# Two-layer graph network: spline convolution, then tensor-product convolution, with normalisation

A Trainium2 kernel in raw Bass, and a series of changes to it. Each change is traced through the code, then its result is given.

The kernel sums edge messages into `acc` for two graph layers and then normalises the nodes in `tensor_nodes`. Edges are handled in `B` = 125 groups of `U` = 5 units, each of `G` = 5 tiles of 128 edges, and the groups are repeated for as many window passes as `span_i` demands. The gpsimd queue gathers source rows by `idx`, the vector and scalar queues build operands in `SLOTS` = 3 rotating buffers, the tensor queue multiplies into PSUM, and the vector queue adds window results into `acc`. Within a layer the queues are ordered by counting semaphores, many of them started at `CREDIT` = 5 so that the first waits on a buffer pass. Each layer's edge work runs in a `Block` of its own, `tensor_nodes` in a third, and buffers in `keep` live through all of them.

## The inputs

The reference program's inputs, by name, type and shape:

~~~text
x: float32 [12500, 32]
src: int32 [400000]
dst: int32 [400000]
edge_attr_2: float32 [400000, 2]
edge_attr_3: float32 [400000, 3]
edge_weight: float32 [400000]
L0_gnn_weight: float32 [9, 32, 32]
L0_gnn_root_w: float32 [32, 32]
L0_gnn_root_b: float32 [32]
L1_gnn_w1: float32 [1, 64]
L1_gnn_b1: float32 [64]
L1_gnn_w2: float32 [64, 384]
L1_gnn_b2: float32 [384]
~~~

## The kernel

This version passes the check below. Parts that the changes do not touch are left out, as marked.

~~~python
from contextlib import ExitStack
import concourse.bass as bass
from concourse import mybir
ALU = mybir.AluOpType
ACT = mybir.ActivationFunctionType
F32 = mybir.dt.float32
I32 = mybir.dt.int32
AX_X = mybir.AxisListType.X
P = 128
N = 12500
E = 400000
C = 32
T = E // P
G = 5
U = 5
B = T // (G * U)
TPP = 25
PL = T // TPP
WINDOW = 64
NP, NJ = 125, 100
TW = 6
HID = 64
R = 384
MUL = 8
ROW = 96
EPS = 1e-5
SLOTS = 3
CREDIT = U
SLOT = [u % SLOTS for u in range(U)]
AGO = [u - max(w for w in range(u - U, u) if SLOT[w % U] == SLOT[u]) for u in range(U)]
def back(g, u, k):
    return (g, u - k) if u >= k else (g - 1, u - k + U)
def place(g, u):
    return (g, u) if u < U else (g + 1, u - U)
def done(g, u):
    return g * U + (u + 1)
def freed(g, u):
    return g * U + (u - AGO[u] + 1 + CREDIT)
def filled(g, u, each):
    same = [w for w in range(U) if SLOT[w] == SLOT[u]]
    return g * (len(same) * each) + (same.index(u) + 1) * each
def build_program(nc, x, src, dst, edge_attr_2, edge_attr_3, edge_weight, weight0, root_w, root_b,
                  w1, b1, w2, b2, out):
    spans_dram = nc.dram_tensor("spans_dram", (PL, TW), F32).ap()
    table_dram = nc.dram_tensor("table_dram", (N, ROW), F32).ap()
    with ExitStack() as whole:
        def sbuf(name, shape, dtype=F32, scope=whole):
            return scope.enter_context(nc.sbuf_tensor(name, shape, dtype))
        keep = {
# ... lines 50 to 52 left out
            "nodes": sbuf("nodes", [P, NJ * C]),
            "ident": sbuf("ident", [P, P]),
            "iota": sbuf("iota", [P, WINDOW]),
            "window": sbuf("window", [P, WINDOW]),
            "level": sbuf("level", [48, C]),
            "share": sbuf("share", [48, 1]),
            "base_f": sbuf("base_f", [P, B * TW]),
            "base_now": sbuf("base_now", [1, B * TW]),
            "base_i": sbuf("base_i", [1, B * U], I32),
            "span_i": sbuf("span_i", [1, 1], I32),
            "idx": [sbuf("idx_a", [P, 3, G], I32), sbuf("idx_b", [P, 2, G], I32)],
        }
        spline_layer(nc, keep, x, src, dst, edge_attr_2, edge_attr_3, weight0, root_w, root_b, spans_dram, table_dram)
        tensor_edges(nc, keep, src, table_dram, edge_weight, w1, b1, w2, b2)
        tensor_nodes(nc, keep, out)
ROWSPLIT = ((0, 112), (112, NP))
EDGES = G * P
def unit_edges(array, i, u0, n):
    part = array[bass.ds(i * (U * EDGES) + u0 * EDGES, n * EDGES)]
    return part.rearrange("(u p j) -> p u j", u=n, j=G)
def unit_vectors(array, i, n):
    part = array[bass.ds(i * (U * EDGES), U * EDGES)]
    return part.rearrange("(u p j) c -> p u (j c)", u=U, j=G)
def load_passes(eng, keep):
    return eng.value_load(keep["span_i"][0:1, 0:1], min_val=0, max_val=N - 1) // WINDOW + 1
def start_passes(dve, keep, step, steps):
    dve.tensor_scalar(keep["window"][:, :], keep["iota"][:, :], -float(WINDOW), None, ALU.add)
    dve.tensor_scalar(keep["base_now"][:, :], keep["base_f"][0:1, :], -float(WINDOW), None, ALU.add).then_inc(step, 1)
    dve.wait_ge(step, steps + 1)
    return steps + 1
def next_pass(dve, keep, step, before):
    dve.tensor_scalar(keep["window"][:, :], keep["window"][:, :], float(WINDOW), None, ALU.add)
    dve.tensor_scalar(keep["base_now"][:, :], keep["base_now"][:, :], float(WINDOW), None, ALU.add).then_inc(step, 1)
    dve.wait_ge(step, before + 1)
    dve.tensor_scalar(keep["base_i"][:, :].rearrange("o (b u) -> o b u", u=U),
                      keep["base_now"][:, :].rearrange("o (b w) -> o b w", w=TW)[:, :, 0:U], float(N), None, ALU.min).then_inc(step, 1)
    dve.wait_ge(step, before + 2)
def load_offsets(nc, keep, first, n=U):
    row = keep["base_i"][0:1, bass.ds(first, n)]
    _, values = nc.values_load_multi_w_load_instructions(row, engines=(mybir.EngineType.DVE,), min_val=0, max_val=N,
                                                         skip_runtime_bounds_check_because="first destinations are node numbers, and clamped to N")
    return values
def load_indices(sp, src, idx, idx_landed, half, i):
    u0, n = ((0, 3), (3, 2))[half]
    sp.dma_start(idx[half][:, :, :], unit_edges(src, i, u0, n)).then_inc(idx_landed[half], 16)
def gather_unit(pool, table, idx, rows, width, u, gathers_begun, rows_landed):
    pool.sem_inc(gathers_begun, 1)
    for j in range(G):
        pool.indirect_dma_start(out=rows[u][:, j, 0:width], out_offset=None, in_=table,
                                in_offset=bass.IndirectOffsetOnAxis(ap=idx[u // 3][:, u % 3, j:j + 1], axis=0)
                                ).then_inc(rows_landed[u], 16)
PARTS = ((0, 10), (10, 20), (30, 20), (50, 20), (70, 20), (90, 10))
CHUNKS = len(PARTS)
Q = max(q for _, q in PARTS)
def part_of(nodes, n):
    q0, q = PARTS[n]
    return nodes[0:NP, q0 * C:(q0 + q) * C].rearrange("p (q c) -> p q c", c=C)
def variance(dve, square, var, link):
    link(dve.tensor_reduce(var, square, AX_X, ALU.add))
    return dve.tensor_scalar(var, var, 1.0 / C, EPS, ALU.mult, ALU.add)
def scale(dve, part, var, approx, half, link):
    link(dve.reciprocal(approx, approx))
    link(dve.tensor_tensor(half, approx, var, ALU.mult))
    link(dve.scalar_tensor_tensor(out=half, in0=half, scalar=-0.5, in1=approx, op0=ALU.mult, op1=ALU.mult))
    link(dve.scalar_tensor_tensor(out=var, in0=half, scalar=1.5, in1=approx, op0=ALU.add, op1=ALU.mult))
    return dve.tensor_tensor(part, part, var.unsqueeze(2).to_broadcast(list(part.shape)), ALU.mult)
def spline_layer(nc, keep, x, src, dst, edge_attr_2, edge_attr_3, weight0, root_w, root_b, spans_dram, table_dram):
    acc, rel_t, rho_t, nodes, ident, base_f, idx = (keep[k] for k in ("acc", "rel_t", "rho_t", "nodes", "ident", "base_f", "idx"))
    K = 9 * C
    CH = K // 3
    UG = U * G
    STEPS = 11
    HALF = 6400
    with ExitStack() as ctx:
        def sbuf(name, shape, dtype=F32):
            return ctx.enter_context(nc.sbuf_tensor(name, shape, dtype))
        def psum(name, shape):
            return ctx.enter_context(nc.psum_tensor(name, shape, F32))
        def ring(name, shape, dtype=F32, n=SLOTS):
            return [sbuf(f"{name}{k}", shape, dtype) for k in range(n)]
        def sem(name):
            return ctx.enter_context(nc.semaphore(name))
# ... lines 135 to 146 left out
        table = sbuf("table", [NP, NJ * ROW])
        dst_i = table[0:PL, 0:TPP * P].bitcast(I32)
        span5, spans, widest = sbuf("span5", [PL, U]), sbuf("spans", [PL, TW]), sbuf("widest", [1, 1])
        rw, rws = sbuf("rw", [P, P]), sbuf("rws", [P, P])
# ... lines 151 to 165 left out
        window_ps = own_ps[:, 0:WINDOW]
        basis = [own_ps[:, WINDOW + n * 9 * G:WINDOW + (n + 1) * 9 * G].rearrange("e (t k) -> e t k", k=9) for n in range(SLOTS)]
        dst_landed, nodes_landed, rw_landed, bias_landed = sem("dst_landed"), sem("nodes_landed"), sem("rw_landed"), sem("bias_landed")
        ident_made, zeroed, spans_ready, spans_stored = sem("ident_made"), sem("zeroed"), sem("spans_ready"), sem("spans_stored")
        base_landed, span_ready, step, prep = sem("base_landed"), sem("span_ready"), sem("l0_step"), sem("prep")
        rw_turned, rw_ready, x_turned, x_copied = sem("rw_turned"), sem("rw_ready"), sem("x_turned"), sem("x_copied")
        root_ready, root_used = sem("root_ready"), sem("root_used")
        wk_landed, wk_ready = sem("wk_landed"), sem("wk_ready")
        idx_landed = [sem("l0_idx_a_landed"), sem("l0_idx_b_landed")]
        gathers_begun, window_ready, stream_landed, drained = sem("l0_gathers_begun"), sem("l0_window_ready"), sem("stream_landed"), sem("drained")
        rows_landed = [sem(f"l0_rows_landed{n}") for n in range(U)]
        basis_ready, spread_ready, hot_ready, near_ready = sem("basis_ready"), sem("spread_ready"), sem("l0_hot_ready"), sem("near_ready")
        summed, sums_ready, msg_ready, added = sem("summed"), sem("sums_ready"), sem("l0_msg_ready"), sem("l0_added")
        flat_ready, folded, folds_begun = sem("flat_ready"), sem("folded"), sem("folds_begun")
        agg_turned, agg_used, centred, squared = sem("agg_turned"), sem("agg_used"), sem("centred"), sem("squared")
        var_ready, root_taken, normal, table_ready = sem("var_ready"), sem("root_taken"), sem("normal"), sem("table_ready")
        table_stored, adds_done, normal_step = sem("table_stored"), sem("adds_done"), sem("normal_step")
        acc_zeroed = sem("acc_zeroed")
        block = ctx.enter_context(nc.Block())
        GROUPS = [(n, min(4, (NJ - n) // 4)) for n in range(0, NJ, 16)]
        @block.sync
        def _(sp):
            for h in range(2):
                load_indices(sp, src, idx, idx_landed, h, 0)
            by_batch = dst.rearrange("(p f) -> p f", p=PL)
            by_node = x.rearrange("(p j) c -> p (j c)", p=NP)
            for lo, hi in ROWSPLIT:
                sp.dma_start(dst_i[lo:hi, :], by_batch[lo:hi, :]).then_inc(dst_landed, 16)
            sp.wait_ge(zeroed, 1)
            for q in range(4):
                sp.dma_start(rws[q * C:(q + 1) * C, q * C:(q + 1) * C], root_w).then_inc(rw_landed, 16)
            sp.dma_start(bias[:, :, :], root_b.rearrange("(o p c) -> o p c", o=1, p=1).to_broadcast([1, 4, C])).then_inc(bias_landed, 16)
            for lo, hi in ROWSPLIT:
                sp.dma_start(nodes[lo:hi, :], by_node[lo:hi, :]).then_inc(nodes_landed, 16)
            for c in range(3):
                sp.dma_start(wk[0:CH, c, 0:C], weight0[3 * c:3 * c + 3].rearrange("k i o -> (k i) o")).then_inc(wk_landed, 16)
            def load_streams(i):
                sp.dma_start(dst_s[:, :, :], unit_edges(dst, i, 0, U)).then_inc(stream_landed, 16)
                sp.dma_start(pos_s[:, :, :], unit_vectors(edge_attr_2, i, 2)).then_inc(stream_landed, 16)
                sp.dma_start(vec_s[:, :, :], unit_vectors(edge_attr_3, i, 3)).then_inc(stream_landed, 16)
            load_streams(0)
            sp.wait_ge(spans_ready, 1)
            sp.dma_start(spans_dram, spans[:, :]).then_inc(spans_stored, 16)
            sp.wait_ge(spans_stored, 16)
            sp.dma_start(base_f[:, :], spans_dram.rearrange("(o b) w -> o (b w)", o=1).to_broadcast([P, B * TW])).then_inc(base_landed, 16)
            sp.wait_ge(span_ready, 1)
            passes = load_passes(sp, keep)
            with sp.Fori(0, passes) as p:
                def body(i, after):
                    g = p * B + i
                    for h, (u0, u1) in enumerate(((0, 3), (3, U))):
                        for u in range(u0, u1):
                            sp.wait_ge(rows_landed[u], g * (16 * G) + 16 * G)
                        load_indices(sp, src, idx, idx_landed, h, after)
                with sp.Fori(0, B - 1) as i:
                    body(i, i + 1)
                body(B - 1, 0)
            for h in range(2):
                sp.wait_ge(idx_landed[h], passes * (B * 16) + 16)
            sp.wait_ge(stream_landed, passes * (B * 48) + 48)
            for u in range(U):
                sp.wait_ge(rows_landed[u], passes * (B * 16 * G) + 16 * G)
            sp.sem_inc(drained, 1)
            by_node = table_dram.rearrange("(p j) w -> p (j w)", p=NP)
            for n, (q0, q) in enumerate(PARTS):
                cols = slice(q0 * ROW, (q0 + q) * ROW)
                sp.wait_ge(table_ready, n + 1)
                for lo, hi in ROWSPLIT:
                    sp.dma_start(by_node[lo:hi, cols], table[lo:hi, cols]).then_inc(table_stored, 16)
            sp.wait_ge(table_stored, 32 * CHUNKS)
        @block.gpsimd
        def _(pool):
            pool.memset(ident[:, :], 0.0).then_inc(ident_made, 1)
            pool.wait_ge(ident_made, 1)
            pool.affine_select(out=ident[:, :], in_=ident[:, :], compare_op=ALU.not_equal, fill=1.0, base=0,
                               pattern=[[-1, P]], channel_multiplier=1).then_inc(ident_made, 1)
            pool.iota(keep["iota"][:, :], [[1, WINDOW]], base=0, channel_multiplier=0,
                      allow_small_or_imprecise_dtypes=True).then_inc(ident_made, 1)
            for u in range(U):
                if u in (0, 3):
                    pool.wait_ge(idx_landed[u // 3], 16)
                gather_unit(pool, x, idx, rows, C, u, gathers_begun, rows_landed)
            pool.wait_ge(span_ready, 1)
            passes = load_passes(pool, keep)
            with pool.Fori(0, passes) as p:
                with pool.Fori(0, B) as i:
                    g = p * B + i
                    for u in range(U):
                        pool.wait_ge(spread_ready, done(g, u))
                        if u in (0, 3):
                            pool.wait_ge(idx_landed[u // 3], g * 16 + 32)
                        gather_unit(pool, x, idx, rows, C, u, gathers_begun, rows_landed)
        @block.vector
        def _(dve):
            steps = [0]
            def link(ins):
                steps[0] += 1
                ins.then_inc(step, 1)
                dve.wait_ge(step, steps[0])
            dve.memset(rws[:, :], 0.0)
            link(dve.memset(wk[:, :, :], 0.0))
            dve.memset(wk[CH:CH + 1, 2, C:C + 1], 1.0).then_inc(wk_ready, 1)
            dve.sem_inc(zeroed, 1)
            dve.memset(ones[:, :], 1.0).then_inc(rw_ready, 1)
            for n in range(SLOTS):
# ... lines 271 to 274 left out
            blocks = rw[:, :].rearrange("p (q c) -> p q c", c=C)
            link(dve.tensor_tensor(rw[:, :], x_ps[0][:, 0:P], ident[:, :], ALU.add))
            link(dve.tensor_reduce(mid_r[:, :], blocks, AX_X, ALU.add))
            link(dve.tensor_scalar(mid_r[:, :], mid_r[:, :], 1.0 / C, None, ALU.mult))
            dve.tensor_tensor(blocks, blocks, mid_r[:, :].unsqueeze(2).to_broadcast([P, 4, C]), ALU.subtract).then_inc(rw_ready, 1)
            dve.wait_ge(bias_landed, 16)
            link(dve.tensor_reduce(mid_b[:, :], bias[:, 0, :], AX_X, ALU.add))
            link(dve.tensor_scalar(mid_b[:, :], mid_b[:, :], 1.0 / C, None, ALU.mult))
            dve.tensor_tensor(bias[:, :, :], bias[:, :, :], mid_b[:, :].unsqueeze(2).to_broadcast([1, 4, C]), ALU.subtract).then_inc(rw_ready, 1)
            dve.wait_ge(dst_landed, 32)
# ... lines 285 to 303 left out
                def chain(ins, k):
                    ins.then_inc(prep, 1)
                    dve.wait_ge(prep, g * STEPS + k)
# ... lines 307 to 323 left out
                def chain(ins, k):
                    ins.then_inc(prep, 1)
                    dve.wait_ge(prep, g * STEPS + k)
# ... lines 327 to 336 left out
            def build(g, i, u):
# ... lines 338 to 346 left out
                dve.wait_ge(basis_ready, done(g, u))
                dve.wait_ge(rows_landed[u], g * (16 * G) + 16 * G)
                dve.tensor_tensor(spread[s][:, :, 0:K].rearrange("e t (k c) -> e t k c", c=C),
                                  basis[s].unsqueeze(3).to_broadcast([P, G, 9, C]),
                                  rows[u][:, :, :].unsqueeze(2).to_broadcast([P, G, 9, C]), ALU.mult).then_inc(spread_ready, 1)
            def add(g, u, offset):
                dve.wait_ge(msg_ready, g + 2)
                dve.wait_ge(added, g * U + (u + CREDIT))
                at = acc[0:C + 1, bass.ds(offset, WINDOW)]
                dve.tensor_tensor(at, at, msg_ps[0:C + 1, u * WINDOW:(u + 1) * WINDOW], ALU.add).then_inc(added, 1)
# ... lines 357 to 359 left out
            LAG = 2
# ... lines 361 to 393 left out
            def link_n(ins):
                linked[0] += 1
                ins.then_inc(normal_step, 1)
                dve.wait_ge(normal_step, linked[0])
# ... lines 398 to 420 left out
        def _(pe):
            pe.wait_ge(ident_made, 2)
            pe.wait_ge(rw_landed, 64)
            pe.transpose(x_ps[0][:, 0:P], rws[:, :], ident[:, :]).then_inc(rw_turned, 1)
            pe.wait_ge(nodes_landed, 32)
            pe.wait_ge(rw_ready, 3)
# ... lines 427 to 450 left out
            def sum_edges(g, u):
                s = SLOT[u]
                pe.wait_ge(hot_ready, done(g, u))
                pe.wait_ge(spread_ready, done(g, u))
                pe.wait_ge(flat_ready, freed(g, u))
                for j in range(G):
                    last = pe.matmul(sums_ps[s][0:WINDOW, 0:K + 1], hot[s][:, j, :], spread[s][:, j, :], start=(j == 0), stop=(j == G - 1))
                last.then_inc(summed, 1)
            def fold(g, u):
                pe.wait_ge(flat_ready, done(g, u) + CREDIT)
                pe.wait_ge(sums_ready, freed(g, u))
                pe.sem_inc(folds_begun, 1)
                for c in range(3):
                    last = pe.transpose(fold_ps[SLOT[u]][0:CH + 1, c, :], flat[SLOT[u]][:, c * CH:c * CH + CH + 1], ident[0:WINDOW, 0:WINDOW])
                last.then_inc(folded, 1)
            def weigh(g):
                pe.wait_ge(sums_ready, done(g, U - 1) + CREDIT)
                pe.wait_ge(added, g * U + CREDIT)
                for c in range(3):
                    m = CH + (c == 2)
                    last = pe.matmul(msg_ps[0:C + 1, 0:U * WINDOW], wk[0:m, c, :], sums[0:m, c, :], start=(c == 0), stop=(c == 2))
                last.then_inc(msg_ready, 1)
            with pe.Fori(0, passes) as p:
# ... lines 474 to 489 left out
                body(B - 1, False, True)
            pe.wait_ge(added, passes * (B * U) + CREDIT)
            pe.sem_inc(adds_done, 1)
            for n, (q0, qn) in enumerate(PARTS):
# ... lines 494 to 502 left out
        def _(act):
            act.wait_ge(ident_made, 2)
            act.activation(acc[0:C + 1, HALF:], ident[0:C + 1, 64:65].to_broadcast([C + 1, 12800 - HALF]), ACT.Copy).then_inc(acc_zeroed, 1)
            for m in range(len(GROUPS) + 1):
                if m < len(GROUPS):
# ... lines 508 to 512 left out
                if m >= 1:
                    j0, steps = GROUPS[m - 1]
                    act.wait_ge(root_ready, m)
                    act.activation(nodes[0:NP, j0 * C:j0 * C + steps * P], root_ps[(m - 1) % 2][0:NP, 0:steps * P], ACT.Copy).then_inc(root_used, 1)
            act.sem_inc(flat_ready, CREDIT)
            act.sem_inc(sums_ready, CREDIT)
            act.wait_ge(span_ready, 1)
            passes = load_passes(act, keep)
            def load_streams(g, after):
                act.wait_ge(prep, g * STEPS + STEPS)
                act.dma_start(dst_s[:, :, :], unit_edges(dst, after, 0, U)).then_inc(stream_landed, 16)
                act.dma_start(pos_s[:, :, :], unit_vectors(edge_attr_2, after, 2)).then_inc(stream_landed, 16)
                act.dma_start(vec_s[:, :, :], unit_vectors(edge_attr_3, after, 3)).then_inc(stream_landed, 16)
            def lengths(g):
                act.wait_ge(prep, g * STEPS + 2)
                act.activation(near[:, :], length[:, :], ACT.Sqrt).then_inc(near_ready, 1)
            with act.Fori(0, passes) as p:
                lengths(p * B)
                def flatten(g, u):
                    act.wait_ge(summed, done(g, u) + CREDIT)
                    act.wait_ge(folded, freed(g, u))
                    act.activation(flat[SLOT[u]][:, :], sums_ps[SLOT[u]][0:WINDOW, 0:K + 1], ACT.Copy).then_inc(flat_ready, 1)
                def collect(g, u):
                    act.wait_ge(folded, done(g, u) + CREDIT)
                    act.wait_ge(msg_ready, g + 1)
                    act.activation(sums[:, :, u * WINDOW:(u + 1) * WINDOW], fold_ps[SLOT[u]][0:CH + 1, :, :], ACT.Copy).then_inc(sums_ready, 1)
# ... lines 539 to 573 left out
def tensor_edges(nc, keep, src, table_dram, edge_weight, w1, b1, w2, b2):
# ... lines 575 to 577 left out
    RA = 16 * 16
    OUTS = 16 + 3 * MUL
    I17 = 17
    HALF = 16 * I17
    X, Y = 3, G - 3
    with ExitStack() as ctx:
        def sbuf(name, shape, dtype=F32):
            return ctx.enter_context(nc.sbuf_tensor(name, shape, dtype))
        def ring(name, shape, dtype=F32):
            return [sbuf(f"{name}{n}", shape, dtype) for n in range(SLOTS)]
        def psum(name, shape):
            return ctx.enter_context(nc.psum_tensor(name, shape, F32))
        def sem(name):
            return ctx.enter_context(nc.semaphore(name))
        rows = [sbuf(f"rows1_{n}", [P, G, ROW]) for n in range(U)]
        dist_ab = sbuf("dist_ab", [P, 3 * G * P])
        DIST = ((0, 3), (3, U))
        dist = [dist_ab[HID * h:HID * (h + 1), (u - DIST[h][0]) * G * P:(u - DIST[h][0] + 1) * G * P] for u, h in enumerate((0, 0, 0, 1, 1))]
        hidden = ring("hidden", [P, G * P])
        hot = ring("hot1", [P, G, WINDOW])
        rho5 = ring("rho5", [P, G, 5])
        one = sbuf("one", [P, 1])
        red = ring("red", [P, 2 * 16])
        along = sbuf("along", [P, G, MUL])
        prods = ring("prods", [P, G, OUTS, I17])
        w2p = sbuf("w2p", [P, R])
        w2raw = sbuf("w2raw", [HID + 1, R])
        dots, turn_a, turn_b = [sbuf(name, [P, G, 3, MUL]) for name in ("dots", "turn_a", "turn_b")]
        w1c, b1c = sbuf("w1c", [P, 1]), sbuf("b1c", [P, 1])
        radial = [psum("radial_x", [P, X, 512]), psum("radial_y", [P, Y, 512])]
        sums_ps = [psum(f"sums1_ps{n}", [P, 512]) for n in range(SLOTS)]
        TURN = 320
        gathers_begun = sem("l1_gathers_begun")
        step, w_landed, w_zero, w_ready = sem("l1_step"), sem("w_landed"), sem("w_zero"), sem("w_ready")
        rows_landed = [sem(f"l1_rows_landed{n}") for n in range(U)]
        idx_landed, indices_done = [sem("l1_idx_a_landed"), sem("l1_idx_b_landed")], sem("l1_indices_done")
        dists_done = sem("dists_done")
        dist_landed, acc_clear = [sem("dist_a_landed"), sem("dist_b_landed")], sem("acc_clear")
        level_step = sem("level_step")
        hidden_ready, hot_ready, rho_ready = sem("hidden_ready"), sem("l1_hot_ready"), sem("rho_ready")
        window_ready, apart_ready = sem("l1_window_ready"), sem("apart_ready")
        dots_ready, turns_ready, inputs_ready = sem("dots_ready"), sem("turns_ready"), sem("inputs_ready")
        radial_ready = [sem("radial_x_ready"), sem("radial_y_ready")]
        prods_ready = [sem("prods_x_ready"), sem("prods_y_ready")]
        along_ready, full_ready, summed, red_ready = sem("along_ready"), sem("full_ready"), sem("l1_summed"), sem("red_ready")
# ... lines 623 to 631 left out
        def _(sp):
            for h in range(2):
                sp.sem_inc(idx_landed[h], 16)
            for h in range(2):
                load_dist(sp, 0, h)
            sp.dma_start(w2raw[0:HID, :], w2).then_inc(w_landed, 16)
            sp.dma_start(w2raw[HID:HID + 1, :], b2.rearrange("(o r) -> o r", o=1)).then_inc(w_landed, 16)
            for h in range(2):
                sp.dma_start(w1c[HID * h:HID * (h + 1), :], w1.rearrange("o h -> h o")).then_inc(w_landed, 16)
                sp.dma_start(b1c[HID * h:HID * (h + 1), :], b1.rearrange("(h o) -> h o", o=1)).then_inc(w_landed, 16)
            passes = load_passes(sp, keep)
            with sp.Fori(0, passes) as p:
                def body(i, after):
                    g = p * B + i
                    for h, (u0, u1) in enumerate(DIST):
                        for u in range(u0, u1):
                            sp.wait_ge(rows_landed[u], (g + 1) * (16 * G))
                        load_indices(sp, src, idx, idx_landed, h, after)
                with sp.Fori(0, B - 1) as i:
                    body(i, i + 1)
                body(B - 1, 0)
            for h in range(2):
                sp.wait_ge(idx_landed[h], passes * (B * 16) + 16)
            sp.sem_inc(indices_done, 1)
        @block.gpsimd
        def _(pool):
            pool.sem_inc(prods_ready[1], CREDIT)
            passes = load_passes(pool, keep)
            with pool.Fori(0, passes) as p:
                with pool.Fori(0, B) as i:
                    g = p * B + i
                    for u in range(U):
                        pool.wait_ge(prods_ready[1], g * U + (u - U + 1 + CREDIT))
                        if u in (0, 3):
                            pool.wait_ge(idx_landed[u // 3], (g + 1) * 16)
                        gather_unit(pool, table_dram, idx, rows, ROW, u, gathers_begun, rows_landed)
        @block.scalar
        def _(act):
            act.activation(acc[0:48, 6400:], ident[0:48, 64:65].to_broadcast([48, 6400]), ACT.Copy).then_inc(acc_clear, 1)
            act.wait_ge(w_landed, 96)
            act.sem_inc(hidden_ready, CREDIT)
            passes = load_passes(act, keep)
            with act.Fori(0, passes) as p:
                act.wait_ge(window_ready, p + 2)
                def body(i, after):
                    g = p * B + i
                    for u in range(U):
                        s = SLOT[u]
                        tiles = bass.ds(i * (U * G) + u * G, G)
                        act.wait_ge(full_ready, freed(g, u))
                        act.activation(rho5[s][:, :, 0:3], rho_t[:, tiles, :], ACT.Copy)
                        act.activation(rho5[s][:, :, 3:5], rho_t[:, tiles, 0:2], ACT.Copy).then_inc(rho_ready, 1)
                        h = 0 if u < DIST[0][1] else 1
                        act.wait_ge(dist_landed[h], (g + 1) * 16)
                        act.wait_ge(radial_ready[1], freed(g, u))
                        act.activation(hidden[s][0:HID, :].rearrange("h (j p) -> h j p", p=P), dist[u].rearrange("h (p j) -> h j p", j=G), ACT.Relu, bias=b1c[HID * h:HID * (h + 1), 0:1],
                                       scale=w1c[HID * h:HID * (h + 1), 0:1]
                                       ).then_inc(hidden_ready, 1)
                        act.wait_ge(summed, freed(g, u))
                        for j in range(G):
                            last = act.activation(hot[s][:, j, :], keep["window"][:, :], ACT.Abs,
                                                  bias=rel_t[:, bass.ds(i * (U * G) + (u * G + j), 1)], scale=-1.0)
                        last.then_inc(apart_ready, 1)
                        act.wait_ge(apart_ready, done(g, u))
                        act.activation(hot[s][:, :, :], hot[s][:, :, :], ACT.Relu, bias=one[:, 0:1], scale=-1.0).then_inc(hot_ready, 1)
                        if u + 1 in (DIST[0][1], DIST[1][1]):
                            act.wait_ge(hidden_ready, done(g, u) + CREDIT)
                            load_dist(act, after, h)
                with act.Fori(0, B - 1) as i:
                    body(i, i + 1)
                body(B - 1, 0)
            for h in range(2):
                act.wait_ge(dist_landed[h], passes * (B * 16) + 16)
            act.sem_inc(dists_done, 1)
        @block.tensor
        def _(pe):
            pe.wait_ge(w_ready, 1)
            pe.sem_inc(radial_ready[1], CREDIT)
            passes = load_passes(pe, keep)
            def radials(g, u):
                s = SLOT[u]
                pe.wait_ge(hidden_ready, done(g, u) + CREDIT)
                for h, (j0, tiles) in enumerate(((0, X), (X, Y))):
                    pe.wait_ge(prods_ready[h], g * U + (u + CREDIT))
                    for j in range(tiles):
                        last = pe.matmul(radial[h][:, j, 0:R], hidden[s][:, (j0 + j) * P:(j0 + j + 1) * P], w2p[:, :],
                                         start=True, stop=True)
                    last.then_inc(radial_ready[h], 1)
            def sum_edges(g, u):
                s = SLOT[u]
                pe.wait_ge(full_ready, done(g, u) + CREDIT)
                pe.wait_ge(hot_ready, done(g, u))
                pe.wait_ge(added, freed(g, u))
                for j in range(G):
                    for k in range(2):
                        last = pe.matmul(sums_ps[s][k * WINDOW:(k + 1) * WINDOW, 0:HALF], hot[s][:, j, :],
                                         prods[s][:, j, MUL + 16 * k:MUL + 16 * (k + 1), :].rearrange("e o i -> e (o i)"),
                                         start=(j == 0), stop=(j == G - 1))
                last.then_inc(summed, 1)
            def turn(g, u):
                s = SLOT[u]
                pe.wait_ge(red_ready, done(g, u))
                for k in range(2):
                    last = pe.matmul(sums_ps[s][k * 32:(k + 1) * 32, TURN:TURN + WINDOW], red[s][:, :], ident[:, k * WINDOW:(k + 1) * WINDOW],
                                     start=True, stop=True)
                last.then_inc(turned, 1)
            with pe.Fori(0, passes) as p:
                radials(p * B, 0)
                def body(i, first, last):
                    g = p * B + i
                    for u in range(U):
                        if u + 1 < U:
                            radials(g, u + 1)
                        elif not last:
                            radials(g + 1, 0)
                        sum_edges(g, u)
                        if u >= 1 or not first:
                            turn(*back(g, u, 1))
                    if last:
                        turn(g, U - 1)
                body(0, True, False)
                with pe.Fori(1, B - 1) as i:
                    body(i, False, False)
                body(B - 1, False, True)
        @block.vector
        def _(dve):
            for n in range(SLOTS):
                dve.memset(hidden[n][HID:P, :], 0.0).then_inc(w_zero, 1)
            dve.memset(w2p[:, :], 0.0).then_inc(w_zero, 1)
            dve.memset(one[:, :], 1.0).then_inc(window_ready, 1)
            dve.wait_ge(w_zero, SLOTS + 1)
            for n in range(SLOTS):
                dve.memset(hidden[n][HID:HID + 1, :], 1.0)
                dve.memset(red[n][:, :], 0.0)
                dve.memset(prods[n][:, :, MUL:2 * MUL, 16:I17], 0.0)
            dve.wait_ge(w_landed, 96)
            used = ident[0:48, 0:64].rearrange("k (h w) -> k h w", w=32)[:, :, 0:16]
            dve.tensor_reduce(keep["share"][:, :], used, mybir.AxisListType.XY, ALU.add).then_inc(level_step, 1)
            dve.wait_ge(level_step, 1)
            dve.tensor_scalar(keep["share"][:, :], keep["share"][:, :], -1.0 / C, None, ALU.mult).then_inc(level_step, 1)
            dve.wait_ge(level_step, 2)
            dve.tensor_scalar(keep["level"][:, :].rearrange("k (h w) -> k h w", w=16), used, keep["share"][:, 0:1], None, ALU.add)
            K = HID + 1
            mul2 = lambda lo: w2raw[:, lo:lo + 64].rearrange("h (u v) -> h u v", v=MUL)
            r11 = w2raw[:, 192:R].rearrange("h (u v k) -> h u v k", v=MUL, k=3)
            pa = w2p[0:K, 0:RA].rearrange("h (o i) -> h o i", i=16)
            pb = w2p[0:K, RA:R].rearrange("h (o i) -> h o i", i=16)
            dve.tensor_scalar(pa[:, MUL:16, 0:MUL], mul2(0), c00, None, ALU.mult)
            dve.tensor_scalar(pa[:, MUL:16, MUL:16], mul2(64), c01, None, ALU.mult)
            dve.tensor_scalar(pa[:, 0:MUL, 0:MUL], mul2(128), c10, None, ALU.mult)
            dve.tensor_scalar(pa[:, 0:MUL, MUL:16], r11[:, :, :, 2], k2, None, ALU.mult)
            dve.tensor_scalar(pb[:, :, MUL:16], r11[:, :, :, 1], k1, None, ALU.mult)
            dve.tensor_scalar(pb[:, :, 0:MUL], r11[:, :, :, 2], -k2 / 3.0, None, ALU.mult).then_inc(w_zero, 1)
            dve.wait_ge(w_zero, SLOTS + 2)
            dve.scalar_tensor_tensor(out=pb[:, :, 0:MUL], in0=r11[:, :, :, 0], scalar=k0, in1=pb[:, :, 0:MUL], op0=ALU.mult,
                                     op1=ALU.add).then_inc(w_ready, 1)
            dve.sem_inc(added, CREDIT)
            dve.sem_inc(prods_ready[0], CREDIT)
            dve.sem_inc(full_ready, CREDIT)
            dve.sem_inc(summed, CREDIT)
            steps = start_passes(dve, keep, step, 0)
            passes = load_passes(dve, keep)
            VEC = [P, G, 3, MUL]
            def inputs_a(g, i, u):
                s = SLOT[u]
                tiles = bass.ds(i * (U * G) + u * G, G)
                comp = rows[u][:, :, :].rearrange("e t (k w) -> e t k w", w=16)
                dve.wait_ge(rho_ready, done(g, u))
                dve.wait_ge(rows_landed[u], (g + 1) * (16 * G))
                dve.tensor_tensor(dots[:, :, :, :], comp[:, :, 1:4, 0:MUL], rho5[s][:, :, 0:3].unsqueeze(3).to_broadcast(VEC), ALU.mult
                                  ).then_inc(dots_ready, 1)
# ... lines 803 to 805 left out
            def inputs_b(g, u):
# ... lines 807 to 811 left out
                dve.tensor_tensor(comp[:, :, 1:4, MUL:16], turn_a[:, :, :, :], turn_b[:, :, :, :], ALU.subtract).then_inc(inputs_ready, 1)
            def products(g, u, h, first_of=None):
                s = SLOT[u]
                j0, tiles = ((0, X), (X, Y))[h]
                if h == 0:
                    dve.wait_ge(inputs_ready, done(g, u))
                    dve.wait_ge(summed, freed(g, u))
                dve.wait_ge(radial_ready[h], done(g, u) + (CREDIT if h else 0))
                comp = rows[u][:, j0:j0 + tiles, :].rearrange("e t (k w) -> e t k w", w=16)
                ra = radial[h][:, :, 0:RA].rearrange("e t (o i) -> e t o i", i=16)
# ... lines 822 to 829 left out
            def reduce_along(g, u):
                for h in range(2):
                    dve.wait_ge(prods_ready[h], done(g, u) + CREDIT)
                dve.tensor_reduce(along[:, :, :], prods[SLOT[u]][:, :, 0:MUL, 0:16], AX_X, ALU.add).then_inc(along_ready, 1)
            def spread_along(g, u):
# ... lines 835 to 840 left out
            def reduce_sums(g, u):
                s = SLOT[u]
                dve.wait_ge(summed, done(g, u) + CREDIT)
                dve.tensor_reduce(red[s][:, 0:16], sums_ps[s][:, 0:HALF].rearrange("w (o i) -> w o i", i=I17), AX_X, ALU.add
                                  ).then_inc(red_ready, 1)
            def add(g, u, offset):
                dve.wait_ge(turned, done(g, u))
                dve.wait_ge(added, g * U + (u + CREDIT))
                at = acc[0:48, bass.ds(offset, WINDOW)]
                dve.tensor_tensor(at, at, sums_ps[SLOT[u]][0:48, TURN:TURN + WINDOW], ALU.add).then_inc(added, 1)
# ... lines 851 to 886 left out
def tensor_nodes(nc, keep, out):
    acc, nodes, level = keep["acc"], keep["nodes"], keep["level"]
    with ExitStack() as ctx:
        def ring(name, shape):
            return [ctx.enter_context(nc.sbuf_tensor(f"{name}{k}", shape, F32)) for k in range(2)]
        def sem(name):
            return ctx.enter_context(nc.semaphore(name))
        agg_ps = [ctx.enter_context(nc.psum_tensor(f"agg1_ps{n}", [P, 2, 512], F32)) for n in range(2)]
# ... lines 895 to 899 left out
        def _(pe):
            for n, (q0, qn) in enumerate(PARTS):
                if n >= 2:
                    pe.wait_ge(centred, n - 1)
                for q in range(qn):
                    h, at = q // (qn // 2), (q % (qn // 2)) * C
                    j = q0 + q
                    last = pe.matmul(agg_ps[n % 2][0:NP, h, at:at + C], acc[0:48, j:j + NJ * (NP - 1) + 1:NJ], level[:, :],
                                     start=True, stop=True)
                last.then_inc(turned, 1)
        @block.vector
        def _(dve):
            steps = [0]
            def link(ins):
                steps[0] += 1
                ins.then_inc(step, 1)
                dve.wait_ge(step, steps[0])
            for n in range(CHUNKS + 2):
                if n < CHUNKS:
                    q = PARTS[n][1]
                    agg = agg_ps[n % 2][0:NP, :, 0:(q // 2) * C].rearrange("p h (q c) -> p h q c", c=C)
                    part = part_of(nodes, n).rearrange("p (h q) c -> p h q c", h=2)
                    dve.wait_ge(turned, n + 1)
                    dve.tensor_tensor(part, part, agg, ALU.add).then_inc(centred, 1)
                if 1 <= n <= CHUNKS:
                    b, q = (n - 1) % 2, PARTS[n - 1][1]
                    if n >= 3:
                        dve.wait_ge(result, n - 2)
                    dve.wait_ge(squared, n)
                    variance(dve, sq[b][:, 0:q, :], var[b][:, 0:q], link).then_inc(var_ready, 1)
                if n >= 2:
                    b, q = n % 2, PARTS[n - 2][1]
                    dve.wait_ge(root_taken, n - 1)
                    scale(dve, part_of(nodes, n - 2), var[b][:, 0:q], rootv[b][:, 0:q], mean[b][:, 0:q], link).then_inc(result, 1)
        @block.scalar
        def _(act):
            for n in range(CHUNKS + 1):
                if n < CHUNKS:
                    act.wait_ge(centred, n + 1)
                    act.activation(sq[n % 2][:, 0:PARTS[n][1], :], part_of(nodes, n), ACT.Square).then_inc(squared, 1)
                if n >= 1:
                    b, q = (n - 1) % 2, PARTS[n - 1][1]
                    act.wait_ge(var_ready, n)
                    act.activation(rootv[b][:, 0:q], var[b][:, 0:q], ACT.Sqrt).then_inc(root_taken, 1)
        @block.sync
        def _(sp):
            by_node = out.rearrange("(p j) c -> p (j c)", p=NP)
            for n, (q0, q) in enumerate(PARTS):
                cols = slice(q0 * C, (q0 + q) * C)
                sp.wait_ge(result, n + 1)
                for lo, hi in ROWSPLIT:
                    sp.dma_start(by_node[lo:hi, cols], nodes[lo:hi, cols]).then_inc(stored, 16)
            sp.wait_ge(stored, 32 * CHUNKS)
_INS = ["x", "src", "dst", "edge_attr_2", "edge_attr_3", "edge_weight", "L0_gnn_weight", "L0_gnn_root_w", "L0_gnn_root_b",
        "L1_gnn_w1", "L1_gnn_b1", "L1_gnn_w2", "L1_gnn_b2"]
def kernel(**inputs):
# ... lines 956 to 961 left out
    for name in _INS:
        a = _np.ascontiguousarray(inputs[name])
        arrays[f"in_{name}"] = a
        args.append(nc.dram_tensor(f"in_{name}", a.shape, _mybir.dt.from_np(a.dtype), kind="ExternalInput").ap())
    result = nc.dram_tensor("out", (N, C), _mybir.dt.float32, kind="ExternalOutput").ap()
# ... lines 967 to 970 left out
~~~

## The check

Each version is built for the chip and then run in the instruction-level simulator with its race detector on. The run must end, and the outputs must be finite and agree with the reference within bounds. A version can fail by a data race (a PSUM bank conflict among them), a semaphore race, a deadlock, NaN or inf, wrong values, a read of memory that it has not written, or a refusal by the build. The simulator fills memory that was never written with NaN and refuses most reads of bytes that still belong to an earlier tile.

## Change 1, to the kernel above

~~~diff
--- before.py
+++ after.py
@@ -61,6 +61,7 @@
             "base_i": sbuf("base_i", [1, B * U], I32),
             "span_i": sbuf("span_i", [1, 1], I32),
             "idx": [sbuf("idx_a", [P, 3, G], I32), sbuf("idx_b", [P, 2, G], I32)],
+            "spacer": sbuf("spacer", [P, U * G]),
         }
         spline_layer(nc, keep, x, src, dst, edge_attr_2, edge_attr_3, weight0, root_w, root_b, spans_dram, table_dram)
         tensor_edges(nc, keep, src, table_dram, edge_weight, w1, b1, w2, b2)
@@ -95,12 +96,15 @@
 def load_indices(sp, src, idx, idx_landed, half, i):
     u0, n = ((0, 3), (3, 2))[half]
     sp.dma_start(idx[half][:, :, :], unit_edges(src, i, u0, n)).then_inc(idx_landed[half], 16)
-def gather_unit(pool, table, idx, rows, width, u, gathers_begun, rows_landed):
+def gather_unit(pool, table, idx, rows, width, u, spacer, spaced, before, gathers_begun, rows_landed):
+    pool.wait_ge(spaced, before + 1)
     pool.sem_inc(gathers_begun, 1)
     for j in range(G):
         pool.indirect_dma_start(out=rows[u][:, j, 0:width], out_offset=None, in_=table,
                                 in_offset=bass.IndirectOffsetOnAxis(ap=idx[u // 3][:, u % 3, j:j + 1], axis=0)
                                 ).then_inc(rows_landed[u], 16)
+        last = pool.memset(spacer[:, u * G + j:u * G + j + 1], 0.0)
+    last.then_inc(spaced, 1)
 PARTS = ((0, 10), (10, 20), (30, 20), (50, 20), (70, 20), (90, 10))
 CHUNKS = len(PARTS)
 Q = max(q for _, q in PARTS)
@@ -172,6 +176,7 @@
         root_ready, root_used = sem("root_ready"), sem("root_used")
         wk_landed, wk_ready = sem("wk_landed"), sem("wk_ready")
         idx_landed = [sem("l0_idx_a_landed"), sem("l0_idx_b_landed")]
+        spaced = sem("l0_spaced")
         gathers_begun, window_ready, stream_landed, drained = sem("l0_gathers_begun"), sem("l0_window_ready"), sem("stream_landed"), sem("drained")
         rows_landed = [sem(f"l0_rows_landed{n}") for n in range(U)]
         basis_ready, spread_ready, hot_ready, near_ready = sem("basis_ready"), sem("spread_ready"), sem("l0_hot_ready"), sem("near_ready")
@@ -241,10 +246,11 @@
                                pattern=[[-1, P]], channel_multiplier=1).then_inc(ident_made, 1)
             pool.iota(keep["iota"][:, :], [[1, WINDOW]], base=0, channel_multiplier=0,
                       allow_small_or_imprecise_dtypes=True).then_inc(ident_made, 1)
+            pool.sem_inc(spaced, CREDIT)
             for u in range(U):
                 if u in (0, 3):
                     pool.wait_ge(idx_landed[u // 3], 16)
-                gather_unit(pool, x, idx, rows, C, u, gathers_begun, rows_landed)
+                gather_unit(pool, x, idx, rows, C, u, keep["spacer"], spaced, u, gathers_begun, rows_landed)
             pool.wait_ge(span_ready, 1)
             passes = load_passes(pool, keep)
             with pool.Fori(0, passes) as p:
@@ -254,7 +260,7 @@
                         pool.wait_ge(spread_ready, done(g, u))
                         if u in (0, 3):
                             pool.wait_ge(idx_landed[u // 3], g * 16 + 32)
-                        gather_unit(pool, x, idx, rows, C, u, gathers_begun, rows_landed)
+                        gather_unit(pool, x, idx, rows, C, u, keep["spacer"], spaced, g * U + (U + u), gathers_begun, rows_landed)
         @block.vector
         def _(dve):
             steps = [0]
@@ -607,7 +613,7 @@
         radial = [psum("radial_x", [P, X, 512]), psum("radial_y", [P, Y, 512])]
         sums_ps = [psum(f"sums1_ps{n}", [P, 512]) for n in range(SLOTS)]
         TURN = 320
-        gathers_begun = sem("l1_gathers_begun")
+        gathers_begun, spaced = sem("l1_gathers_begun"), sem("l1_spaced")
         step, w_landed, w_zero, w_ready = sem("l1_step"), sem("w_landed"), sem("w_zero"), sem("w_ready")
         rows_landed = [sem(f"l1_rows_landed{n}") for n in range(U)]
         idx_landed, indices_done = [sem("l1_idx_a_landed"), sem("l1_idx_b_landed")], sem("l1_indices_done")
@@ -656,6 +662,7 @@
         @block.gpsimd
         def _(pool):
             pool.sem_inc(prods_ready[1], CREDIT)
+            pool.sem_inc(spaced, CREDIT)
             passes = load_passes(pool, keep)
             with pool.Fori(0, passes) as p:
                 with pool.Fori(0, B) as i:
@@ -664,7 +671,7 @@
                         pool.wait_ge(prods_ready[1], g * U + (u - U + 1 + CREDIT))
                         if u in (0, 3):
                             pool.wait_ge(idx_landed[u // 3], (g + 1) * 16)
-                        gather_unit(pool, table_dram, idx, rows, ROW, u, gathers_begun, rows_landed)
+                        gather_unit(pool, table_dram, idx, rows, ROW, u, keep["spacer"], spaced, g * U + u, gathers_begun, rows_landed)
         @block.scalar
         def _(act):
             act.activation(acc[0:48, 6400:], ident[0:48, 64:65].to_broadcast([48, 6400]), ACT.Copy).then_inc(acc_clear, 1)
~~~

`gather_unit` now follows each gather with a `memset` of one `spacer` column, and a new semaphore `spaced`, started at `CREDIT`, is waited on before each unit. Two things are to be checked: whether the wait for `before + 1` orders each `memset` after the previous write of its column, and whether the second layer's first `spacer` writes are ordered after the first layer's last ones.

In the first layer `pool.sem_inc(spaced, CREDIT)` puts 5 on the semaphore, and each unit adds 1. Number the units n = 0, 1, 2 and so on: `u` in the prologue and `g * U + (U + u)` in the loop both make `before` equal n. From n = 5 on, a count of n + 1 needs n - 4 finished units, so unit n - 5 is finished. That unit last wrote the same five columns. Its increment sits on the `memset` for j = 4; each Q7 core takes instructions in strict order and an instruction completes on all eight cores, so j = 0 to 3 are finished too.

The second layer's `spaced` also starts at 5, so its units 0 to 4 pass at once and the order must come from the boundary between the two `Block`s. The kernel above already depends on such a boundary. The last `add` into `acc` waits for `turned` from the tensor queue's final `turn(g, U - 1)`, yet the first matmul of `tensor_nodes` reads `acc` with no wait. A closed block therefore orders the first layer's `memset` writes before the second's.

Verdict: it passes the check.

Result: the version passed the check.

## Change 2, to the kernel above

~~~diff
--- before.py
+++ after.py
@@ -61,6 +61,7 @@
             "base_i": sbuf("base_i", [1, B * U], I32),
             "span_i": sbuf("span_i", [1, 1], I32),
             "idx": [sbuf("idx_a", [P, 3, G], I32), sbuf("idx_b", [P, 2, G], I32)],
+            "spacer": sbuf("spacer", [P, 1]),
         }
         spline_layer(nc, keep, x, src, dst, edge_attr_2, edge_attr_3, weight0, root_w, root_b, spans_dram, table_dram)
         tensor_edges(nc, keep, src, table_dram, edge_weight, w1, b1, w2, b2)
@@ -95,12 +96,13 @@
 def load_indices(sp, src, idx, idx_landed, half, i):
     u0, n = ((0, 3), (3, 2))[half]
     sp.dma_start(idx[half][:, :, :], unit_edges(src, i, u0, n)).then_inc(idx_landed[half], 16)
-def gather_unit(pool, table, idx, rows, width, u, gathers_begun, rows_landed):
+def gather_unit(pool, table, idx, rows, width, u, spacer, gathers_begun, rows_landed):
     pool.sem_inc(gathers_begun, 1)
     for j in range(G):
         pool.indirect_dma_start(out=rows[u][:, j, 0:width], out_offset=None, in_=table,
                                 in_offset=bass.IndirectOffsetOnAxis(ap=idx[u // 3][:, u % 3, j:j + 1], axis=0)
                                 ).then_inc(rows_landed[u], 16)
+        pool.memset(spacer[:, :], 0.0)
 PARTS = ((0, 10), (10, 20), (30, 20), (50, 20), (70, 20), (90, 10))
 CHUNKS = len(PARTS)
 Q = max(q for _, q in PARTS)
@@ -244,7 +246,7 @@
             for u in range(U):
                 if u in (0, 3):
                     pool.wait_ge(idx_landed[u // 3], 16)
-                gather_unit(pool, x, idx, rows, C, u, gathers_begun, rows_landed)
+                gather_unit(pool, x, idx, rows, C, u, keep["spacer"], gathers_begun, rows_landed)
             pool.wait_ge(span_ready, 1)
             passes = load_passes(pool, keep)
             with pool.Fori(0, passes) as p:
@@ -254,7 +256,7 @@
                         pool.wait_ge(spread_ready, done(g, u))
                         if u in (0, 3):
                             pool.wait_ge(idx_landed[u // 3], g * 16 + 32)
-                        gather_unit(pool, x, idx, rows, C, u, gathers_begun, rows_landed)
+                        gather_unit(pool, x, idx, rows, C, u, keep["spacer"], gathers_begun, rows_landed)
         @block.vector
         def _(dve):
             steps = [0]
@@ -664,7 +666,7 @@
                         pool.wait_ge(prods_ready[1], g * U + (u - U + 1 + CREDIT))
                         if u in (0, 3):
                             pool.wait_ge(idx_landed[u // 3], (g + 1) * 16)
-                        gather_unit(pool, table_dram, idx, rows, ROW, u, gathers_begun, rows_landed)
+                        gather_unit(pool, table_dram, idx, rows, ROW, u, keep["spacer"], gathers_begun, rows_landed)
         @block.scalar
         def _(act):
             act.activation(acc[0:48, 6400:], ident[0:48, 64:65].to_broadcast([48, 6400]), ACT.Copy).then_inc(acc_clear, 1)
~~~

`gather_unit` now follows each gather with a `memset` of the single-column buffer `spacer`, with no new semaphore or wait. Two things are to be checked: whether the gathers' reads of `idx` and counts on `rows_landed` stay as their waiters expect, and whether successive `memset` writes to the same bytes of `spacer` are ordered as the race detector requires.

Each gather still carries `.then_inc(rows_landed[u], 16)`, so a unit adds 5 × 16 = 80, the amount by which the waits `g * (16 * G) + 16 * G` advance. The new `memset` has no `then_inc` and writes only `spacer`. `load_indices` still rewrites `idx` only after those 80 per unit have arrived. The gathers and their waiters keep their order.

`spacer` is `[P, 1]`, and `pool.memset(spacer[:, :], 0.0)` runs for j = 0 to 4 on the same bytes. Between the `memset` for j = 0 and the one for j = 1 stands only the next gather, on whose `rows_landed` the gpsimd queue does not wait. Its earlier waits, on `ident_made` and `idx_landed[0]`, precede both writes. The Trainium skill, "GPSIMD Engine Reference", states that completion gates only what waits on the instruction's semaphore and does not hold back the next Pool instruction. The second write is therefore unordered after the first, already in unit 0.

A chip would not be harmed: each core writes its own 16 partitions in order, and always zero. The race detector's rule is broken all the same.

Verdict: it fails with a data race.

Result: the version failed with a data race.

~~~text
RaceCondition: Single-core race (core 0)
WRITE(spacer) without proper synchronization with prior op WRITE(spacer) which is Pool instruction #10, but this WRITE is only synchronized with Pool instructions through #5.
Prior Instruction I-199 :  PL Memset out=[dt.float32@spacer_set:[[1, 128], [1, 1]]] mode=Const constant=0 
Current Instruction I-203 :  PL Memset out=[dt.float32@spacer_set:[[1, 128], [1, 1]]] mode=Const constant=0 
~~~

## Change 3, on top of change 1

~~~diff
--- before.py
+++ after.py
@@ -61,7 +61,7 @@
             "base_i": sbuf("base_i", [1, B * U], I32),
             "span_i": sbuf("span_i", [1, 1], I32),
             "idx": [sbuf("idx_a", [P, 3, G], I32), sbuf("idx_b", [P, 2, G], I32)],
-            "spacer": sbuf("spacer", [P, U * G]),
+            "spacer": sbuf("spacer", [P, G]),
         }
         spline_layer(nc, keep, x, src, dst, edge_attr_2, edge_attr_3, weight0, root_w, root_b, spans_dram, table_dram)
         tensor_edges(nc, keep, src, table_dram, edge_weight, w1, b1, w2, b2)
@@ -103,7 +103,7 @@
         pool.indirect_dma_start(out=rows[u][:, j, 0:width], out_offset=None, in_=table,
                                 in_offset=bass.IndirectOffsetOnAxis(ap=idx[u // 3][:, u % 3, j:j + 1], axis=0)
                                 ).then_inc(rows_landed[u], 16)
-        last = pool.memset(spacer[:, u * G + j:u * G + j + 1], 0.0)
+        last = pool.memset(spacer[:, j:j + 1], 0.0)
     last.then_inc(spaced, 1)
 PARTS = ((0, 10), (10, 20), (30, 20), (50, 20), (70, 20), (90, 10))
 CHUNKS = len(PARTS)
@@ -246,7 +246,7 @@
                                pattern=[[-1, P]], channel_multiplier=1).then_inc(ident_made, 1)
             pool.iota(keep["iota"][:, :], [[1, WINDOW]], base=0, channel_multiplier=0,
                       allow_small_or_imprecise_dtypes=True).then_inc(ident_made, 1)
-            pool.sem_inc(spaced, CREDIT)
+            pool.sem_inc(spaced, 1)
             for u in range(U):
                 if u in (0, 3):
                     pool.wait_ge(idx_landed[u // 3], 16)
@@ -662,7 +662,7 @@
         @block.gpsimd
         def _(pool):
             pool.sem_inc(prods_ready[1], CREDIT)
-            pool.sem_inc(spaced, CREDIT)
+            pool.sem_inc(spaced, 1)
             passes = load_passes(pool, keep)
             with pool.Fori(0, passes) as p:
                 with pool.Fori(0, B) as i:
~~~

`spacer` shrinks to `G` columns shared by all units, and `spaced` starts at 1 instead of `CREDIT` in both layers. Two things are to be checked: whether waiting for `before + 1` now implies that the preceding unit's last `memset` has completed, and whether that one increment also covers the unit's earlier `memset` writes before their columns are rewritten.

`pool.sem_inc(spaced, 1)` starts the count at 1, and every unit adds 1 when its last `memset` completes. With n the unit's running number, `before` is n in the prologue, in the first layer's loop and in the second layer's `g * U + u`. The wait asks for n + 1, which is reached only when all n preceding units, 0 to n - 1, have raised `spaced`. Unit 0 needs 1 and has it. The awaited `memset` always stands earlier on the same queue, so no circle arises.

The increment belongs to j = 4, while columns 0 to 3 were written earlier in the unit. The Trainium skill, "TensorE: Matmul & The Clock Gate", gives GPSIMD a strict FIFO per Q7 core. An instruction completes when all eight cores are done, so each core has finished its shares of j = 0 to 3 by then. Within a unit each of the `G` columns is written once.

The second layer's first wait is met by its own 1, but the first layer's `Block` has closed. `tensor_nodes` relies on the same kind of boundary when its first matmul reads `acc` without a wait.

Verdict: it passes the check.

Result: the version passed the check.
